# A change to a kernel

A Trainium2 kernel in raw Bass. Each change is traced through the code before it is run; then its result is given, and at the end why.

## The inputs

From the reference program:

~~~python
kernel_name = 'mk_gnn_resnorm_d2_gnn_r8_1b3ecb'
~~~

The reference program's inputs, by name, type and shape:

~~~text
x: float32 [6250, 256]
src: int32 [200000]
dst: int32 [200000]
edge_weight: float32 [200000]
node_vec: float32 [6250]
L0_gnn_gat_w: float32 [256, 256]
L0_gnn_gat_a_src: float32 [4, 64]
L0_gnn_gat_a_tgt: float32 [4, 64]
L0_gnn_gat_b: float32 [256]
L0_gnn_ln_local_g: float32 [256]
L0_gnn_ln_local_b: float32 [256]
L0_gnn_ln_global_g: float32 [256]
L0_gnn_ln_global_b: float32 [256]
L0_gnn_ln2_g: float32 [256]
L0_gnn_ln2_b: float32 [256]
L0_gnn_in_proj_w: float32 [512, 256]
L0_gnn_conv_w: float32 [256, 4]
L0_gnn_conv_b: float32 [256]
L0_gnn_x_proj_w: float32 [48, 256]
L0_gnn_dt_proj_w: float32 [256, 16]
L0_gnn_dt_proj_b: float32 [256]
L0_gnn_A_log: float32 [256, 16]
L0_gnn_D_param: float32 [256]
L0_gnn_out_proj_w: float32 [256, 256]
L0_gnn_wl: float32 [256, 256]
L0_gnn_wg: float32 [256, 256]
L0_gnn_ff1_w: float32 [512, 256]
L0_gnn_ff1_b: float32 [512]
L0_gnn_ff2_w: float32 [256, 512]
L0_gnn_ff2_b: float32 [256]
L1_gnn_W: float32 [256, 256]
L1_gnn_b: float32 [256]
L1_gnn_gamma: float32 [256]
L1_gnn_beta: float32 [256]
~~~

## The kernel

This version passes the check below. Parts that the changes do not touch are left out, as marked.

~~~python
from contextlib import ExitStack
import concourse.bass as bass
from concourse import mybir
F32 = mybir.dt.float32
BF16 = mybir.dt.bfloat16
I32 = mybir.dt.int32
ALU = mybir.AluOpType
ACT = mybir.ActivationFunctionType
AX = mybir.AxisListType
N, E, D = 6250, 200000, 256
HEADS, HD = 4, 64
TP = 125
TILES = N // TP
KB = 8
EDGES_SB = KB * TP
NSB = E // EDGES_SB
W = 48
NA = N + W + 6
ROW = D + HEADS
DSTATE, DCONV, DTR = 16, 4, 16
CH = 500
CT = CH // TP
NCH = -(-N // CH)
NP = NCH * CH
HI, LO = 98, 64
NHIST = HI * LO
SPLITS = 3
EPS = 1e-5
NEG = -3.0e38
class Link:
    def __init__(self, eng, sem):
        self.eng, self.sem, self.n = eng, sem, 0
# ... lines 33 to 36 left out
    def restart(self):
        self.eng.sem_clear(self.sem)
        self.n = 0
# ... lines 40 to 42 left out
    def sb(self, name, shape, dt=F32):
        return self.stack.enter_context(self.nc.sbuf_tensor(self.prefix + name, shape, dt))
    def ps(self, name, shape, dt=F32):
        return self.stack.enter_context(self.nc.psum_tensor(self.prefix + name, shape, dt))
    def sem(self, name):
        self.sems.append(self.nc.alloc_semaphore(self.prefix + name))
        return self.sems[-1]
# ... lines 50 to 52 left out
def rsqrt(v, link, out, value, half, square):
    MAGIC, STEPS = float(0x5F3759DF), 3
    link(v.tensor_scalar(out.bitcast(I32), value.bitcast(I32), 1, None, ALU.logical_shift_right))
    v.tensor_scalar(half, value, -0.5, None, ALU.mult)
    link(v.tensor_scalar(out.bitcast(I32), out.bitcast(I32), -1.0, MAGIC, ALU.mult, ALU.add))
    for _ in range(STEPS):
        link(v.tensor_tensor(square, out, out, ALU.mult))
        link(v.tensor_tensor(square, square, half, ALU.mult))
        link(v.scalar_tensor_tensor(out, square, 1.5, out, ALU.add, ALU.mult))
def tables_block(nc, A, S, K):
    G = 5
    GN = G * TP
    HC = 16
    HSTEPS = E // TP // HC
    with ExitStack() as stack:
        M = Parts(nc, stack, "tab_")
# ... lines 69 to 95 left out
        const_in, weights_in, dst_in, src_in = (M.sem(n) for n in ("const_in", "weights_in", "dst_in", "src_in"))
# ... lines 97 to 104 left out
        link_v, pad_ready, pad_out = M.sem("link_v"), M.sem("pad_ready"), M.sem("pad_out")
# ... lines 106 to 121 left out
                def step(i, last):
                    for par in range(2):
                        sp.wait_ge(proj_copied, i * (2 * G) + (par + 1) * G)
                        sp.dma_start(rows_dram[bass.ds(i * 2 + par, 1)].rearrange("a p j c -> (a p) j c"),
                                     rows[:, par, :, 0:ROW]).then_inc(rows_out[par], 16)
                        sp.wait_ge(rows_maxed, i * 2 + par + 1)
                        sp.dma_start(scores_dram[bass.ds(i * 2 + par, 1)].rearrange("a p j c -> (a p) j c"),
                                     split[:, par].rearrange("p j s h -> p j (s h)")).then_inc(scores_out[par], 16)
                        if not last:
                            sp.dma_start(xt[:, par], xT[:, :, bass.ds((i * 2 + par + 2) * GN, GN)]).then_inc(xt_in[par], 16)
# ... lines 132 to 163 left out
                def step(i, first):
                    for par in range(2):
                        pe.wait_ge(xt_in[par], (i + 1) * 16)
                        for j in range(G):
                            if not (first and par == 0):
                                pe.wait_ge(proj_copied, i * (2 * G) + (par - 1) * G + j + 1)
                            for k in range(2):
                                last = nc.tensor.matmul(psr[j][:, :], xt[:, par, k, j * TP:(j + 1) * TP], waug[:, k],
                                                        start=(k == 0), stop=(k == 1))
                            last.then_inc(proj_done, 1)
# ... lines 174 to 194 left out
                def step(i, first):
                    for par in range(2):
                        if not first:
                            act.wait_ge(rows_out[par], i * 16)
                            act.wait_ge(scores_out[par], i * 16)
                            act.wait_ge(rows_maxed, i * 2 + par - 1)
                        for j in range(G):
                            act.wait_ge(proj_done, i * (2 * G) + par * G + j + 1)
                            act.copy(rows[:, par, j], psr[j][:, :]).then_inc(proj_copied, 1)
# ... lines 204 to 261 left out
def ranks_block(nc, A, S, K):
    PADT = (NP - N) // TP
    with ExitStack() as stack:
        M = Parts(nc, stack, "rank_")
# ... lines 266 to 268 left out
        x_in, z_ready, z_out, rank_ready, scattered, link_v = (
            M.sem(n) for n in ("x_in", "z_ready", "z_out", "rank_ready", "scattered", "link_v"))
# ... lines 271 to 292 left out
def mamba_block(nc, A, S, K):
    ODD = [1.0 / 13, 1.0 / 11, 1.0 / 9, 1.0 / 7, 1.0 / 5, 1.0 / 3]
    with ExitStack() as stack:
        M = Parts(nc, stack, "mam_")
# ... lines 297 to 319 left out
        pos = M.sb("pos", [128, 2, CH])
# ... lines 321 to 335 left out
        params_in, x_in, x_turned, xT_ready = (M.sem(n) for n in ("params_in", "x_in", "x_turned", "xT_ready"))
# ... lines 337 to 342 left out
        y_ready, out_done, out_copied, stored = (M.sem(n) for n in ("y_ready", "out_done", "out_copied", "stored"))
        a_ready, history, init_ready, link_v, link_a = (M.sem(n) for n in ("a_ready", "history", "init_ready", "link_v", "link_a"))
        with nc.Block() as block:
            @block.sync
            def _(sp):
# ... lines 348 to 353 left out
                ys = S.ys.rearrange("(c j p) f -> c p j f", j=CT, p=TP)
                sp.dma_start(xr[:, :, :], xs[0]).then_inc(x_in, 16)
                def step(c, last):
                    if not last:
                        sp.wait_ge(x_turned, c + 1)
                        sp.dma_start(xr[:, :, :], xs[bass.ds(c + 1, 1)].rearrange("a p j f -> (a p) j f")).then_inc(x_in, 16)
                    sp.wait_ge(out_copied, (c + 1) * CT)
                    sp.dma_start(ys[bass.ds(c, 1)].rearrange("a p j f -> (a p) j f"), yrows[:, :, :]).then_inc(stored, 16)
# ... lines 362 to 534 left out
def edge_pass(nc, A, S, K, weighted):
# ... lines 536 to 543 left out
    with ExitStack() as stack:
        M = Parts(nc, stack, "gat_" if weighted else "gcn_")
# ... lines 546 to 554 left out
        psT = [M.ps(f"psT{i}", [128, 512]) for i in range(2)]
        if weighted:
# ... lines 557 to 568 left out
            emax = M.sb("emax", [TP, KB, HEADS])
# ... lines 570 to 589 left out
        link_v, ticks, credited = M.sem("link_v"), M.sem("ticks"), M.sem("credited")
        key_parts_in, key_ready, key_out, keys_in, col_done, col_copied = (
            M.sem(n) for n in ("key_parts_in", "key_ready", "key_out", "keys_in", "col_done", "col_copied"))
        rows_used = weighed if weighted else summed
        def in_rounds(eng, before, step, after):
            turns = eng.value_load(K.rounds[0:1, 0:1], min_val=1, max_val=-(-N // W))
# ... lines 596 to 607 left out
        def hold(eng, sem, value):
            eng.wait_ge(sem, value)
            eng.sem_inc(ticks, 1)
        with nc.Block() as block:
            @block.sync
            def _(sp):
                if weighted:
                    sp.dma_start(degrow[:, :], S.deg[0:N].rearrange("(t p) -> t p", p=TP)).then_inc(key_parts_in, 16)
                    sp.dma_start(noise[:, :], A.node_vec.rearrange("(t p) -> t p", p=TP)).then_inc(key_parts_in, 16)
                    sp.dma_start(tri[:, :], A.tri).then_inc(key_parts_in, 16)
# ... lines 618 to 625 left out
                def step(m, q, u):
                    s = q * 4 + u
                    n = m * 4 + u
                    hold(sp, summed, DONE(n - 4))
                    sp.dma_start(src[:, u], A.src_cols[bass.ds(s, 1)].rearrange("a p k -> (a p) k")).then_inc(src_in[u], 16)
                    sp.dma_start(dst[:, u], A.dst_cols[bass.ds(s, 1)].rearrange("a p k -> (a p) k")).then_inc(dst_in[u], 16)
                    if weighted:
                        hold(sp, b_done, DONE(n - 2))
                        at = sp.value_load(base_i[0:1, bass.ds(s, 1)], min_val=0, max_val=N)
                        sp.dma_start(dstrow[:, u % 2], A.dst[bass.ds(s * EDGES_SB, EDGES_SB)].partition_broadcast(W)
                                     ).then_inc(dstrow_in[u % 2], 16)
                        sp.dma_start(tscore[:, u % 2], S.stgt[bass.ds(at, W), :]).then_inc(tscore_in[u % 2], 16)
                in_rounds(sp, before, step, nothing)
                if weighted:
                    sp.wait_ge(emax_ready, 1)
                    sp.dma_start(S.emax.rearrange("(p a) -> p a", a=1), emax1[:, :]).then_inc(emax_out, 16)
                    sp.wait_ge(emax_out, 16)
                    sp.dma_start(emaxall[:, :], S.emax.partition_broadcast(TP)).then_inc(emax_in, 16)
            @block.gpsimd
            def _(pool):
                pool.wait_ge(credited, 1)
                def step(m, q, u):
                    s = q * 4 + u
                    hold(pool, src_in[u], (m + 1) * 16)
                    hold(pool, rows_used, DONE(m * 4 + u - 4))
                    for k in range(KB):
                        pool.indirect_dma_start(rows[:, u, k, :], None, table,
                                                bass.IndirectOffsetOnAxis(ap=src[:, u, k:k + 1], axis=0)).then_inc(rows_in[u], 16)
                in_rounds(pool, nothing, step, nothing)
            @block.tensor
            def _(pe):
                if weighted:
                    pe.wait_ge(key_ready, 1)
                    nc.tensor.transpose(psT[0][0:TP, 0:TILES], keyrow[:, :],
                                        K.ident[0:TILES, 0:TILES]).then_inc(col_done, 1)
# ... lines 661 to 699 left out
            def _(act):
                if weighted:
                    act.wait_ge(col_done, 1)
                    act.copy(keycol[:, :], psT[0][0:TP, 0:TILES]).then_inc(col_copied, 1)
                act.wait_ge(credited, 1)
                def copy_sums(n, u):
                    act.wait_ge(summed, DONE(n))
                    act.wait_ge(turned, DONE(n - 2))
                    act.copy(part[:, u % 2], psA[u % 2][:, 0:cols]).then_inc(copied, 1)
                def step(m, q, u):
                    n = m * 4 + u
                    if weighted:
                        act.wait_ge(scored, DONE(n))
                        act.wait_ge(summed, DONE(n - 2))
                        act.activation(wrows[:, u % 2, :, D:ROW], expo[:, u % 2], ACT.Exp).then_inc(w_ready, 1)
                    if not (isinstance(q, int) and q == 0 and u == 0):
                        copy_sums(n - 1, (u - 1) % 4)
# ... lines 717 to 720 left out
            def _(v):
# ... lines 722 to 767 left out
                def scores(m, s, u):
# ... lines 769 to 779 left out
                    v.tensor_tensor(expo[:, u % 2], score[:, :, :], bound[:, :, :], ALU.subtract).then_inc(scored, 1)
                    link(v.tensor_tensor(masked[:, :, :], score[:, :, :], outside[:, u].unsqueeze(2).to_broadcast([TP, KB, HEADS]), ALU.add))
                    link(v.tensor_tensor(emax[:, :, :], emax[:, :, :], masked[:, :, :], ALU.max))
                def window(s):
                    return v.value_load(base_i[0:1, bass.ds(s, 1)], min_val=0, max_val=N)
                def add_sums(m, u, at):
                    n = m * 4 + u
                    hold(v, turned, DONE(n))
                    there = K.sums[:, :, bass.ds(at, W)]
                    if weighted:
                        v.tensor_tensor(K.den[:, bass.ds(at, W)], K.den[:, bass.ds(at, W)], psT[u % 2][0:HEADS + 1, 2 * W:3 * W], ALU.add)
                    v.tensor_tensor(there, there, psT[u % 2][:, 0:2 * W].rearrange("p (k w) -> p k w", k=2), ALU.add).then_inc(added, 1)
                    hold(v, added, DONE(n))
                def weigh(m, s, u):
                    v.wait_ge(w_ready, DONE(m * 4 + u))
                    v.tensor_tensor(wrows[:, u % 2, :, 0:D].rearrange("p k (h f) -> p k h f", h=HEADS),
                                    rows[:, u, :, 0:D].rearrange("p k (h f) -> p k h f", h=HEADS),
                                    wrows[:, u % 2, :, D:ROW].unsqueeze(3).to_broadcast([TP, KB, HEADS, HD]), ALU.mult).then_inc(weighed, 1)
                def before(r):
                    link.restart()
                    select(r * QUADS, 0, 0)
                    select(r * QUADS, 1, 1)
                    if weighted:
                        hold(v, keys_in, (r + 1) * 16)
                def step(m, q, u):
                    s = q * 4 + u
                    known = isinstance(s, int)
                    if u == 0:
                        link.restart()
                    if weighted:
                        scores(m, s, u)
                    if not (known and s >= NSB - 2):
                        select(m + (u + 2) // 4, s + 2, (u + 2) % 4)
                    if weighted:
                        weigh(m, s, u)
                    at = None if known and s == 0 else window(s - 1)
                    if weighted:
                        rank_piece(q, u)
                    if at is not None:
                        add_sums(m - (1 if u == 0 else 0), (u - 1) % 4, at)
                    if known and s == NSB - 1:
                        add_sums(m, u, window(s))
                def after(r):
                    link.restart()
                    link(v.tensor_scalar(base[:, :], base[:, :], float(W), float(N), ALU.add, ALU.min))
                    v.tensor_copy(base_i[:, :], base[0:1, :]).then_inc(base_ready, 1)
                in_rounds(v, before, step, after)
                if weighted:
                    link.restart()
                    v.tensor_reduce(emax1[:, :], emax[:, :, :], axis=AX.XY, op=ALU.max).then_inc(emax_ready, 1)
                    v.wait_ge(emax_in, 16)
                    link(v.tensor_reduce(K.emax[:, :], emaxall[:, :], axis=AX.X, op=ALU.max))
        M.close()
def nodes_block(nc, A, S, K):
# ... lines 834 to 839 stand in the diff
        ff1 = M.sb("ff1", [128, 2, 2 * D])
# ... lines 841 to 867 stand in the diff
        var, rstd, half, square = (M.sb(n, [TP, G]) for n in ("var", "rstd", "half", "square"))
        psR = M.ps("psR", [TP, G, 512])
        psT = M.ps("psT", [128, 2, 512])
# ... lines 871 to 892 stand in the diff
                for t, a in ((wgate[:, 0:2], A.wlT), (wgate[:, 2:4], A.wgT), (ff1[:, :, :], A.ff1_wT), (ff2[:, :, :], A.ff2_wT)):
# ... lines 894 to 997 stand in the diff
                v.wait_ge(weights_in, 96)
                def vec(n):
                    return vecs[:, n].unsqueeze(1).to_broadcast([TP, G, D])
                def layer_norm(out, t, gain=None, shift=None, signal=None):
                    for j in range(G):
                        last = v.bn_stats(stats[:, j], t[:, j])
                    link(last)
                    for j in range(G):
                        last = v.bn_aggr(mv[:, j], stats[:, j])
                    link(last)
                    link(v.tensor_scalar(var[:, :], mv[:, :, 1], EPS, None, ALU.add))
                    rsqrt(v, link, rstd[:, :], var[:, :], half[:, :], square[:, :])
                    for j in range(G):
# ... lines 1011 to 1063 stand in the diff
    CHUNKS = N // CN
    with ExitStack() as stack:
        M = Parts(nc, stack, "out_")
        w = M.sb("w", [128, 2, D])
        vec = M.sb("vec", [128, 3, 2])
        dinv = M.sb("dinv", [128, N])
        g = M.sb("g", [128, 2, CN])
        o = M.sb("o", [128, 2, N])
        stats = M.sb("stats", [128, 2, CHUNKS, 6])
        mv = M.sb("mv", [128, 2, 2])
        gain = M.sb("gain", [128, 2])
        shift = M.sb("shift", [128, 2])
        act_o = M.sb("act_o", [128, 2, CN])
        x1 = M.sb("x1", [TP, 2, D])
        res = M.sb("res", [TP, 2, D])
        stat1 = M.sb("stat1", [TP, 2, 6])
        mv1 = M.sb("mv1", [TP, 2, 2])
        y = M.sb("y", [TP, 2, D])
        var, half, square = (M.sb(n, [128, 2]) for n in ("var", "half", "square"))
        rstd = M.sb("rstd", [TP, 2])
        psO = M.ps("psO", [128, 2, 512])
        psT = M.ps("psT", [TP, 2, 512])
        weights_in, dinv_in, g_ready, o_done, scaled, o_ready = (M.sem(n) for n in ("weights_in", "dinv_in", "g_ready", "o_done", "scaled", "o_ready"))
        norm_ready, relu_ready, turned, x1_in, y_ready, stored = (M.sem(n) for n in ("norm_ready", "relu_ready", "turned", "x1_in", "y_ready", "stored"))
        stat_ready, link_v, link_a, ticks = (M.sem(n) for n in ("stat_ready", "link_v", "link_a", "ticks"))
        def hold(eng, sem, value):
            eng.wait_ge(sem, value)
            eng.sem_inc(ticks, 1)
        def chunks(eng, step):
            step(0, True)
            with eng.Fori(1, CHUNKS) as c:
                step(c, False)
        def by_chunk(dram, c):
            return dram.rearrange("(g j p) c -> g p j c", j=2, p=TP)[bass.ds(c, 1)].rearrange("a p j c -> (a p) j c")
        with nc.Block() as block:
            @block.sync
            def _(sp):
                sp.dma_start(w[:, :, :], A.gcn_w.rearrange("(k p) n -> p k n", p=128)).then_inc(weights_in, 16)
                sp.dma_start(vec[:, :, :], A.colvecs).then_inc(weights_in, 16)
                sp.dma_start(dinv[:, :], S.dinv.partition_broadcast(128)).then_inc(dinv_in, 16)
                def step(c, first):
                    if not first:
                        hold(sp, y_ready, c)
                    sp.dma_start(x1[:, :, :], by_chunk(S.x1, c)).then_inc(x1_in, 16)
                    hold(sp, y_ready, c + 1)
                    sp.dma_start(by_chunk(out, c), y[:, :, :]).then_inc(stored, 16)
                chunks(sp, step)
                sp.wait_ge(stored, 16 * CHUNKS)
            @block.tensor
            def _(pe):
                pe.wait_ge(weights_in, 32)
                def product(c, first):
                    if not first:
# ... lines 1117 to 1122 left out
                def turn(c, first):
                    hold(pe, relu_ready, c + 1)
                    if not first:
                        hold(pe, y_ready, c)
                    for j in range(2):
                        for k in range(2):
                            last = nc.tensor.transpose(psT[:, j, k * 128:(k + 1) * 128], act_o[:, k, j * TP:(j + 1) * TP], K.ident[:, :])
                    last.then_inc(turned, 1)
# ... lines 1131 to 1133 left out
            def _(act):
                def bias(c, first):
# ... lines 1136 to 1139 left out
                def relu(c, first):
# ... lines 1141 to 1144 left out
                    last.then_inc(relu_ready, 1)
                act.wait_ge(weights_in, 32)
# ... lines 1147 to 1150 left out
            def _(v):
                link = Link(v, link_v)
                v.wait_ge(dinv_in, 16)
                def scale(c, first):
                    v.wait_ge(o_done, c + 1)
                    v.tensor_tensor(o[:, :, bass.ds(c * CN, CN)], psO[:, :, 0:CN],
                                    dinv[:, bass.ds(c * CN, CN)].unsqueeze(1).to_broadcast([128, 2, CN]), ALU.mult).then_inc(scaled, 1)
# ... lines 1158 to 1170 left out
                v.tensor_tensor(shift[:, :], vec[:, 2], shift[:, :], ALU.subtract).then_inc(norm_ready, 1)
                link.restart()
                def last_norm(c, first):
# ... lines 1174 to 1185 left out
                    if not first:
                        v.wait_ge(stored, c * 16)
# ... lines 1188 to 1192 left out
def build(nc, A, out):
    S, K = Named(), Named()
    S.proj = nc.dram_tensor("proj_rows", (N, ROW), F32).ap()
    S.stgt = nc.dram_tensor("target_scores", (NA, SPLITS * HEADS), BF16).ap()
    S.smax = nc.dram_tensor("source_maxima", (TP * HEADS,), F32).ap()
    S.low = nc.dram_tensor("window_lows", (NSB,), F32).ap()
    S.span = nc.dram_tensor("superblock_widths", (NSB,), F32).ap()
    S.deg = nc.dram_tensor("out_degrees", (NHIST,), F32).ap()
    S.key = nc.dram_tensor("keys", (N,), F32).ap()
    S.rank = nc.dram_tensor("ranks", (N,), I32).ap()
    S.xs = nc.dram_tensor("ordered_rows", (NP, D), F32).ap()
    S.ys = nc.dram_tensor("mamba_rows", (NP, D), F32).ap()
    S.x1 = nc.dram_tensor("x1_rows", (N, D), F32).ap()
    S.x1d = nc.dram_tensor("x1_scaled_rows", (N, D), F32).ap()
    S.dinv = nc.dram_tensor("degree_scales", (N,), F32).ap()
    S.emax = nc.dram_tensor("score_maxima", (TP,), F32).ap()
    with ExitStack() as stack:
        P = Parts(nc, stack, "")
        K.ident = P.sb("ident", [128, 128])
        K.iota = P.sb("iota", [128, 128])
        K.pidx = P.sb("pidx", [128, 1])
        K.steps = P.sb("steps", [1, 132])
        K.low = P.sb("low", [128, NSB])
        K.smax = P.sb("smax", [TP, HEADS])
        K.rounds = P.sb("rounds", [1, 1], I32)
        K.rank = P.sb("rank", [TP, TILES], I32)
        K.smaller = P.sb("smaller", [TP, 4 * TILES])
        K.ties = P.sb("ties", [TP, TILES])
        K.sums = P.sb("sums", [128, 2, NA])
        K.den = P.sb("den", [HEADS + 1, NA])
        K.emax = P.sb("emax", [TP, 1])
# ... lines 1224 to 1232 left out
def layout(inputs):
# ... lines 1234 to 1241 left out
    halves = lambda a: np.ascontiguousarray(a.reshape(2, 128, -1).transpose(1, 0, 2))
# ... lines 1243 to 1273 left out
~~~

## The check

Each version is built for the chip and then run in the instruction-level simulator with its race detector on. The run must end, and the outputs must be finite and agree with the reference within bounds. A version can fail by a data race, a semaphore race, a deadlock, NaN or inf, wrong values, a read of memory that it has not written, or a refusal by the build. The simulator fills memory that was never written with NaN and refuses most reads of bytes that still belong to an earlier tile. The race detector takes semaphore waits and drains, with what follows from them, as order. Queue order serves between TensorE's matmuls and transposes, except in the row-tile case below; on another engine it does not order a compute instruction's write after an earlier compute instruction's read, whatever the distance. It also counts as data races, when nothing orders them, two engines on one PSUM bank and 32-partition quadrant, reads included; two matmuls from different row tiles of one tiling mode into one bank and quadrant; and two Pool instructions in which different Q7 cores both read or both write the same 16 partitions, the cores being counted from each operand's start partition. A wait on an engine's compute instruction covers its earlier compute instructions. Most reads of SBUF or PSUM bytes last written under another tensor's name are refused, padding included.

## Change 1, to the kernel above

~~~diff
--- before.py
+++ after.py
@@ -834,6 +834,9 @@
     G = 2
     GN = G * TP
     GROUPS = N // GN
+    ENTER, MIX, FEED, LEAVE = range(4)
+    TURNS = GROUPS + LEAVE
+    assert TURNS % 4 == 0
     with ExitStack() as stack:
         M = Parts(nc, stack, "node_")
         wgate = M.sb("wgate", [128, 4, D])
@@ -841,27 +844,27 @@
         ff2 = M.sb("ff2", [128, 4, D])
         ff1_b = M.sb("ff1_b", [128, 4])
         vecs = M.sb("vecs", [TP, 8, D])
-        x = M.sb("x", [TP, G, D])
-        ym = M.sb("ym", [TP, G, D])
-        tsc = M.sb("tsc", [TP, G, SPLITS, HEADS], BF16)
-        rank = M.sb("rank", [TP, G], I32)
+        x = M.sb("x", [TP, 4, G, D])
+        ym = M.sb("ym", [TP, 2, G, D])
+        tsc = M.sb("tsc", [TP, 2, G, SPLITS, HEADS], BF16)
+        rank = M.sb("rank", [TP, 2, G], I32)
         sumsT = M.sb("sumsT", [128, 2, GN])
         denT = M.sb("denT", [HEADS + 1, GN])
         eps_e = M.sb("eps_e", [TP, G, HEADS])
         den = M.sb("den", [TP, G, HEADS])
-        count = M.sb("count", [TP, G])
-        dinv = M.sb("dinv", [TP, G])
+        dinv = M.sb("dinv", [TP, 4, G])
         pre = M.sb("pre", [TP, G, D])
         low = M.sb("low", [TP, G, D])
         pos = M.sb("pos", [TP, G, D])
-        hl = M.sb("hl", [TP, G, D])
-        ha = M.sb("ha", [TP, G, D])
+        hl = M.sb("hl", [TP, 2, G, D])
+        ha = M.sb("ha", [TP, 2, G, D])
         gate = M.sb("gate", [TP, G, D])
-        h = M.sb("h", [TP, G, D])
+        h = M.sb("h", [TP, 2, G, D])
         f = M.sb("f", [TP, G, D])
-        x1 = M.sb("x1", [TP, G, D])
-        x1d = M.sb("x1d", [TP, G, D])
-        hT = M.sb("hT", [128, 4, GN])
+        x1 = M.sb("x1", [TP, 2, G, D])
+        x1d = M.sb("x1d", [TP, 2, G, D])
+        gT = M.sb("gT", [128, 4, GN])
+        hT = M.sb("hT", [128, 2, GN])
         rT = M.sb("rT", [128, 4, GN])
         stats = M.sb("stats", [TP, G, 6])
         mv = M.sb("mv", [TP, G, 2])
@@ -871,22 +874,36 @@
         psG = M.ps("psG", [TP, G, 512])
         psF = M.ps("psF", [128, 2, 512])
         GAT_B, LL_G, LL_B, LG_G, LG_B, L2_G, L2_B, FF2_B = range(8)
-        weights_in, x_in, rank_ready, ym_in = (M.sem(n) for n in ("weights_in", "x_in", "rank_ready", "ym_in"))
-        slices_ready, rows_turned, bound_ready, eps_ready = (M.sem(n) for n in ("slices_ready", "rows_turned", "bound_ready", "eps_ready"))
-        pre_ready, elu_ready, normed, hT_done, hT_ready = (M.sem(n) for n in ("pre_ready", "elu_ready", "normed", "hT_done", "hT_ready"))
+        weights_in, rank_ready = (M.sem(n) for n in ("weights_in", "rank_ready"))
+        stored = [M.sem(f"stored{i}") for i in range(2)]
+        x_in = [M.sem(f"x_in{i}") for i in range(4)]
+        tsc_in = [M.sem(f"tsc_in{i}") for i in range(2)]
+        ym_in = [M.sem(f"ym_in{i}") for i in range(2)]
+        slices_ready, rows_turned, bound_ready, eps_ready, rows_used = (
+            M.sem(n) for n in ("slices_ready", "rows_turned", "bound_ready", "eps_ready", "rows_used"))
+        pre_ready, elu_ready, normed, g_turned, g_copied = (M.sem(n) for n in ("pre_ready", "elu_ready", "normed", "g_turned", "g_copied"))
         gate_done, gate_ready, h_ready, h_turned, h_copied = (M.sem(n) for n in ("gate_done", "gate_ready", "h_ready", "h_turned", "h_copied"))
-        ff1_done, relu_ready, ff2_done, x1_ready, x1_turned, x1_copied = (M.sem(n) for n in (
-            "ff1_done", "relu_ready", "ff2_done", "x1_ready", "x1_turned", "x1_copied"))
-        stored, link_v, link_a, ticks, sums_taken = (M.sem(n) for n in ("stored", "link_v", "link_a", "ticks", "sums_taken"))
+        ff1_done, relu_ready, ff2_done, ff2_used, x1_ready, x1_turned, x1_copied = (M.sem(n) for n in (
+            "ff1_done", "relu_ready", "ff2_done", "ff2_used", "x1_ready", "x1_turned", "x1_copied"))
+        link_v, link_a, ticks = (M.sem(n) for n in ("link_v", "link_a", "ticks"))
         def hold(eng, sem, value):
             eng.wait_ge(sem, value)
             eng.sem_inc(ticks, 1)
-        def groups(eng, step):
-            step(0, True)
-            with eng.Fori(1, GROUPS) as g:
-                step(g, False)
-        def by_group(dram):
-            return dram.rearrange("(g j p) c -> g p j c", j=G, p=TP)
+        def turns(eng, turn):
+            def run(i, u):
+                known = isinstance(i, int)
+                turn(i, u, lambda lag: not known or 0 <= i - lag < GROUPS)
+            for u in range(4):
+                run(u, u)
+            with eng.Fori(1, TURNS // 4 - 1) as q:
+                for u in range(4):
+                    run(q * 4 + u, u)
+            for u in range(4):
+                run(TURNS - 4 + u, u)
+        def by_group(dram, g):
+            return dram.rearrange("(g j p) c -> g p j c", j=G, p=TP)[bass.ds(g, 1)].rearrange("a p j c -> (a p) j c")
+        def later(i, n):
+            return not isinstance(i, int) or i >= n
         with nc.Block() as block:
             @block.sync
             def _(sp):
@@ -894,104 +911,153 @@
                     sp.dma_start(t, a.rearrange("(k p) n -> p k n", p=128)).then_inc(weights_in, 16)
                 sp.dma_start(ff1_b[:, :], A.ff1_b).then_inc(weights_in, 16)
                 sp.dma_start(vecs[:, :, :], A.rowvecs.partition_broadcast(TP)).then_inc(weights_in, 16)
-                def step(g, first):
-                    if not first:
-                        hold(sp, x1_ready, g)
-                    sp.dma_start(x[:, :, :], by_group(A.x)[bass.ds(g, 1)].rearrange("a p j c -> (a p) j c")).then_inc(x_in, 16)
-                    sp.dma_start(tsc[:, :, :, :].rearrange("p j s h -> p j (s h)"), by_group(S.stgt[0:N])[bass.ds(g, 1)].rearrange("a p j c -> (a p) j c")).then_inc(x_in, 16)
-                    hold(sp, x1_ready, g + 1)
-                    sp.dma_start(by_group(S.x1)[bass.ds(g, 1)].rearrange("a p j c -> (a p) j c"), x1[:, :, :]).then_inc(stored, 16)
-                    sp.dma_start(by_group(S.x1d)[bass.ds(g, 1)].rearrange("a p j c -> (a p) j c"), x1d[:, :, :]).then_inc(stored, 16)
-                    with nc.allow_non_contiguous_dma(reason="one value a node"):
-                        sp.dma_start(by_group(S.dinv.rearrange("(n c) -> n c", c=1))[bass.ds(g, 1)].rearrange("a p j c -> (a p) j c"),
-                                     dinv[:, :].unsqueeze(2)).then_inc(stored, 16)
-                groups(sp, step)
-                sp.wait_ge(stored, 48 * GROUPS)
+                def load(g, u):
+                    sp.dma_start(x[:, u], by_group(A.x, g)).then_inc(x_in[u], 16)
+                    sp.dma_start(tsc[:, u % 2].rearrange("p j s h -> p j (s h)"), by_group(S.stgt[0:N], g)).then_inc(tsc_in[u % 2], 16)
+                load(0, 0)
+                def turn(i, u, on):
+                    if on(ENTER) and not (isinstance(i, int) and i + 1 >= GROUPS):
+                        if later(i, 1):
+                            hold(sp, bound_ready, i)
+                        if later(i, 3):
+                            hold(sp, x1_ready, i - 2)
+                        load(i + 1, (u + 1) % 4)
+                    if on(FEED):
+                        g = i - FEED
+                        hold(sp, x1_ready, g + 1)
+                        sp.dma_start(by_group(S.x1, g), x1[:, u % 2]).then_inc(stored[(u - FEED) % 2], 16)
+                        sp.dma_start(by_group(S.x1d, g), x1d[:, u % 2]).then_inc(stored[(u - FEED) % 2], 16)
+                        with nc.allow_non_contiguous_dma(reason="one value a node"):
+                            sp.dma_start(by_group(S.dinv.rearrange("(n c) -> n c", c=1), g),
+                                         dinv[:, (u - FEED) % 4].unsqueeze(2)).then_inc(stored[(u - FEED) % 2], 16)
+                turns(sp, turn)
+                sp.wait_ge(stored[0], 48 * ((GROUPS + 1) // 2))
+                sp.wait_ge(stored[1], 48 * (GROUPS // 2))
             @block.gpsimd
             def _(pool):
-                def step(g, first):
-                    if not first:
-                        hold(pool, x1_ready, g)
-                    pool.tensor_copy(rank[:, :], K.rank[:, bass.ds(g * G, G)]).then_inc(rank_ready, 1)
-                    hold(pool, rank_ready, g + 1)
-                    for j in range(G):
-                        pool.indirect_dma_start(ym[:, j, :], None, S.ys, bass.IndirectOffsetOnAxis(ap=rank[:, j:j + 1], axis=0)).then_inc(ym_in, 16)
-                groups(pool, step)
+                def turn(i, u, on):
+                    if on(ENTER):
+                        if later(i, 2):
+                            hold(pool, rows_used, i - 1)
+                        pool.tensor_copy(rank[:, u % 2], K.rank[:, bass.ds(i * G, G)]).then_inc(rank_ready, 1)
+                        hold(pool, rank_ready, i + 1)
+                        for j in range(G):
+                            pool.indirect_dma_start(ym[:, u % 2, j, :], None, S.ys,
+                                                    bass.IndirectOffsetOnAxis(ap=rank[:, u % 2, j:j + 1], axis=0)).then_inc(ym_in[u % 2], 16)
+                turns(pool, turn)
             @block.tensor
             def _(pe):
                 pe.wait_ge(weights_in, 96)
-                def step(g, first):
-                    hold(pe, slices_ready, g + 1)
-                    if not first:
-                        pe.wait_ge(x1_copied, g)
-                    for j in range(G):
-                        for half in range(2):
-                            nc.tensor.transpose(psR[:, j, half * 128:(half + 1) * 128], sumsT[:, half, j * TP:(j + 1) * TP], K.ident[:, :])
-                        last = nc.tensor.transpose(psR[:, j, D:D + HEADS + 1], denT[:, j * TP:(j + 1) * TP], K.ident[0:HEADS + 1, 0:HEADS + 1])
-                    last.then_inc(rows_turned, 1)
-                    hold(pe, normed, g + 1)
-                    for j in range(G):
-                        for k in range(4):
-                            row = (hl, ha)[k // 2][:, j, (k % 2) * 128:(k % 2 + 1) * 128]
-                            last = nc.tensor.transpose(psT[:, k // 2, (k % 2) * GN + j * TP:(k % 2) * GN + (j + 1) * TP], row, K.ident[0:TP, 0:TP])
-                    last.then_inc(hT_done, 1)
-                    hold(pe, hT_ready, g + 1)
-                    for j in range(G):
-                        for k in range(4):
-                            last = nc.tensor.matmul(psG[:, j, 0:D], hT[:, k, j * TP:(j + 1) * TP], wgate[:, k], start=(k == 0), stop=(k == 3))
-                    last.then_inc(gate_done, 1)
-                    hold(pe, h_ready, g + 1)
-                    for j in range(G):
-                        for k in range(2):
-                            last = nc.tensor.transpose(psT[:, 0, k * GN + j * TP:k * GN + (j + 1) * TP], h[:, j, k * 128:(k + 1) * 128], K.ident[0:TP, 0:TP])
-                    last.then_inc(h_turned, 1)
-                    hold(pe, h_copied, g + 1)
-                    for m in range(4):
-                        for k in range(2):
-                            last = nc.tensor.matmul(psF[:, m // 2, (m % 2) * GN:(m % 2 + 1) * GN], ff1[:, k, m * 128:(m + 1) * 128], hT[:, k],
-                                                    start=(k == 0), stop=(k == 1))
-                    last.then_inc(ff1_done, 1)
-                    hold(pe, relu_ready, g + 1)
-                    for j in range(G):
-                        for k in range(4):
-                            last = nc.tensor.matmul(psG[:, j, 0:D], rT[:, k, j * TP:(j + 1) * TP], ff2[:, k], start=(k == 0), stop=(k == 3))
-                    last.then_inc(ff2_done, 1)
-                    hold(pe, x1_ready, g + 1)
-                    for j in range(G):
-                        for k in range(2):
-                            last = nc.tensor.transpose(psT[:, 0, k * GN + j * TP:k * GN + (j + 1) * TP], x1d[:, j, k * 128:(k + 1) * 128], K.ident[0:TP, 0:TP])
-                    last.then_inc(x1_turned, 1)
-                groups(pe, step)
+                small = K.ident[0:TP, 0:TP]
+                def turn(i, u, on):
+                    if on(ENTER):
+                        hold(pe, slices_ready, i + 1)
+                        if later(i, 1):
+                            hold(pe, rows_used, i)
+                        for j in range(G):
+                            for k in range(2):
+                                nc.tensor.transpose(psR[:, j, k * 128:(k + 1) * 128], sumsT[:, k, j * TP:(j + 1) * TP], K.ident[:, :])
+                            last = nc.tensor.transpose(psR[:, j, D:D + HEADS + 1], denT[:, j * TP:(j + 1) * TP], K.ident[0:HEADS + 1, 0:HEADS + 1])
+                        last.then_inc(rows_turned, 1)
+                    if on(MIX):
+                        s = (u - MIX) % 2
+                        hold(pe, normed, i - MIX + 1)
+                        if later(i, LEAVE + 1):
+                            hold(pe, x1_copied, i - LEAVE)
+                        for j in range(G):
+                            for k in range(4):
+                                row = (hl, ha)[k // 2][:, s, j, (k % 2) * 128:(k % 2 + 1) * 128]
+                                last = nc.tensor.transpose(psT[:, k // 2, (k % 2) * GN + j * TP:(k % 2) * GN + (j + 1) * TP], row, small)
+                        last.then_inc(g_turned, 1)
+                        hold(pe, g_copied, i - MIX + 1)
+                        if later(i, FEED + 1):
+                            hold(pe, ff2_used, i - FEED)
+                        for j in range(G):
+                            for k in range(4):
+                                last = nc.tensor.matmul(psG[:, j, 0:D], gT[:, k, j * TP:(j + 1) * TP], wgate[:, k], start=(k == 0), stop=(k == 3))
+                        last.then_inc(gate_done, 1)
+                    if on(FEED):
+                        g = i - FEED
+                        s = (u - FEED) % 2
+                        hold(pe, h_ready, g + 1)
+                        for j in range(G):
+                            for k in range(2):
+                                last = nc.tensor.transpose(psT[:, 0, k * GN + j * TP:k * GN + (j + 1) * TP], h[:, s, j, k * 128:(k + 1) * 128], small)
+                        last.then_inc(h_turned, 1)
+                        hold(pe, h_copied, g + 1)
+                        for m in range(4):
+                            for k in range(2):
+                                last = nc.tensor.matmul(psF[:, m // 2, (m % 2) * GN:(m % 2 + 1) * GN], ff1[:, k, m * 128:(m + 1) * 128], hT[:, k],
+                                                        start=(k == 0), stop=(k == 1))
+                        last.then_inc(ff1_done, 1)
+                        hold(pe, relu_ready, g + 1)
+                        if on(MIX):
+                            hold(pe, gate_ready, i - MIX + 1)
+                        else:
+                            hold(pe, ff2_used, g)
+                        for j in range(G):
+                            for k in range(4):
+                                last = nc.tensor.matmul(psG[:, j, 0:D], rT[:, k, j * TP:(j + 1) * TP], ff2[:, k], start=(k == 0), stop=(k == 3))
+                        last.then_inc(ff2_done, 1)
+                    if on(LEAVE):
+                        g = i - LEAVE
+                        s = (u - LEAVE) % 2
+                        hold(pe, x1_ready, g + 1)
+                        if on(FEED):
+                            hold(pe, h_copied, i - FEED + 1)
+                        for j in range(G):
+                            for k in range(2):
+                                last = nc.tensor.transpose(psT[:, 1, k * GN + j * TP:k * GN + (j + 1) * TP], x1d[:, s, j, k * 128:(k + 1) * 128], small)
+                        last.then_inc(x1_turned, 1)
+                turns(pe, turn)
             @block.scalar
             def _(act):
                 link = Link(act, link_a)
                 halves = lambda t: t.rearrange("p (k n) -> p k n", k=2)
                 act.wait_ge(weights_in, 96)
-                def step(g, first):
-                    link.restart()
+                def slices(g, first):
+                    if not first:
+                        hold(act, rows_turned, g)
                     act.copy(sumsT[:, :, :], K.sums[:, :, bass.ds(g * GN, GN)])
                     act.copy(denT[:, :], K.den[:, bass.ds(g * GN, GN)]).then_inc(slices_ready, 1)
-                    act.wait_ge(bound_ready, g + 1)
-                    act.activation(eps_e[:, :, :], den[:, :, :], ACT.Exp, scale=-1.0, bias=K.emax[:, 0:1]).then_inc(eps_ready, 1)
-                    act.wait_ge(pre_ready, g + 1)
-                    act.activation(pos[:, :, :], pre[:, :, :], ACT.Relu)
-                    act.activation(low[:, :, :], low[:, :, :], ACT.Exp).then_inc(elu_ready, 1)
-                    act.wait_ge(hT_done, g + 1)
-                    for kk in range(2):
-                        last = act.copy(hT[:, 2 * kk:2 * kk + 2], halves(psT[:, kk, 0:2 * GN]))
-                    last.then_inc(hT_ready, 1)
-                    act.wait_ge(gate_done, g + 1)
-                    link(act.activation(gate[:, :, :], psG[:, :, 0:D], ACT.Exp, scale=-1.0))
-                    act.activation(gate[:, :, :], gate[:, :, :], ACT.Copy, bias=1.0).then_inc(gate_ready, 1)
-                    act.wait_ge(h_turned, g + 1)
-                    act.copy(hT[:, 0:2], halves(psT[:, 0, 0:2 * GN])).then_inc(h_copied, 1)
-                    act.wait_ge(ff1_done, g + 1)
-                    for m in range(4):
-                        last = act.activation(rT[:, m], psF[:, m // 2, (m % 2) * GN:(m % 2 + 1) * GN], ACT.Relu, bias=ff1_b[:, m:m + 1])
-                    last.then_inc(relu_ready, 1)
-                    hold(act, x1_turned, g + 1)
-                    act.copy(K.sums[:, :, bass.ds(g * GN, GN)], halves(psT[:, 0, 0:2 * GN])).then_inc(x1_copied, 1)
-                groups(act, step)
+                slices(0, True)
+                def turn(i, u, on):
+                    if u == 0:
+                        link.restart()
+                    if on(MIX):
+                        g = i - MIX
+                        act.wait_ge(g_turned, g + 1)
+                        for k in range(2):
+                            last = act.copy(gT[:, 2 * k:2 * k + 2], halves(psT[:, k, 0:2 * GN]))
+                        last.then_inc(g_copied, 1)
+                    if on(ENTER):
+                        act.wait_ge(bound_ready, i + 1)
+                        act.activation(eps_e[:, :, :], den[:, :, :], ACT.Exp, scale=-1.0, bias=K.emax[:, 0:1]).then_inc(eps_ready, 1)
+                        if not (isinstance(i, int) and i + 1 >= GROUPS):
+                            slices(i + 1, False)
+                    if on(MIX):
+                        g = i - MIX
+                        act.wait_ge(gate_done, g + 1)
+                        if later(i, 2):
+                            act.wait_ge(h_ready, g)
+                        act.activation(gate[:, :, :], psG[:, :, 0:D], ACT.Tanh, scale=0.5).then_inc(gate_ready, 1)
+                    if on(ENTER):
+                        act.wait_ge(pre_ready, i + 1)
+                        act.activation(pos[:, :, :], pre[:, :, :], ACT.Relu)
+                        act.activation(low[:, :, :], low[:, :, :], ACT.Exp).then_inc(elu_ready, 1)
+                    if on(FEED):
+                        g = i - FEED
+                        act.wait_ge(h_turned, g + 1)
+                        act.copy(hT[:, :, :], halves(psT[:, 0, 0:2 * GN])).then_inc(h_copied, 1)
+                        act.wait_ge(ff1_done, g + 1)
+                        for m in range(4):
+                            last = act.activation(rT[:, m], psF[:, m // 2, (m % 2) * GN:(m % 2 + 1) * GN], ACT.Relu, bias=ff1_b[:, m:m + 1])
+                        last.then_inc(relu_ready, 1)
+                    if on(LEAVE):
+                        g = i - LEAVE
+                        hold(act, x1_turned, g + 1)
+                        act.copy(K.sums[:, :, bass.ds(g * GN, GN)], halves(psT[:, 1, 0:2 * GN])).then_inc(x1_copied, 1)
+                turns(act, turn)
             @block.vector
             def _(v):
                 link = Link(v, link_v)
@@ -1011,53 +1077,70 @@
                         last = v.tensor_scalar(out[:, j], t[:, j], mv[:, j, 0:1], rstd[:, j:j + 1], ALU.subtract, ALU.mult)
                     link(last)
                     if gain is not None:
-                        link(v.tensor_tensor(out[:, :, :], out[:, :, :], vec(gain), ALU.mult))
-                        last = v.tensor_tensor(out[:, :, :], out[:, :, :], vec(shift), ALU.add)
+                        link(v.tensor_tensor(out, out, vec(gain), ALU.mult))
+                        last = v.tensor_tensor(out, out, vec(shift), ALU.add)
                         last.then_inc(signal, 1) if signal is not None else link(last)
-                def step(g, first):
-                    link.restart()
-                    v.wait_ge(x_in, (g + 1) * 32)
-                    link(v.tensor_reduce(den[:, :, :], tsc[:, :, :, :].rearrange("p j s h -> p j h s"), axis=AX.X, op=ALU.add))
-                    link(v.tensor_tensor(den[:, :, :], den[:, :, :], K.smax[:, :].unsqueeze(1).to_broadcast([TP, G, HEADS]), ALU.add))
-                    v.scalar_tensor_tensor(den[:, :, :], den[:, :, :], 0.2, den[:, :, :], ALU.mult, ALU.max).then_inc(bound_ready, 1)
-                    v.wait_ge(ym_in, (g + 1) * 16 * G)
-                    link(v.tensor_tensor(ha[:, :, :], x[:, :, :], ym[:, :, :], ALU.add))
-                    layer_norm(ha, ha, LG_G, LG_B)
-                    v.wait_ge(rows_turned, g + 1)
-                    v.wait_ge(eps_ready, g + 1)
-                    if not first:
-                        v.wait_ge(stored, g * 48)
-                    link(v.scalar_tensor_tensor(den[:, :, :], eps_e[:, :, :], 1e-16, psR[:, :, D:D + HEADS], ALU.mult, ALU.add))
-                    link(v.tensor_scalar(var[:, :], psR[:, :, D + HEADS], 1.0, None, ALU.add))
-                    rsqrt(v, link, dinv[:, :], var[:, :], half[:, :], square[:, :])
-                    link(v.tensor_scalar(den[:, :, :], den[:, :, :], 1e-37, None, ALU.max))
-                    link(v.reciprocal(den[:, :, :], den[:, :, :]))
-                    link(v.tensor_tensor(pre[:, :, :].rearrange("p j (h f) -> p j h f", h=HEADS),
-                                         psR[:, :, 0:D].rearrange("p j (h f) -> p j h f", h=HEADS),
-                                         den[:, :, :].unsqueeze(3).to_broadcast([TP, G, HEADS, HD]), ALU.mult))
-                    link(v.tensor_tensor(pre[:, :, :], pre[:, :, :], x[:, :, :], ALU.add))
-                    link(v.tensor_tensor(pre[:, :, :], pre[:, :, :], vec(GAT_B), ALU.add))
-                    v.tensor_scalar(low[:, :, :], pre[:, :, :], 0.0, None, ALU.min).then_inc(pre_ready, 1)
-                    v.wait_ge(elu_ready, g + 1)
-                    link(v.scalar_tensor_tensor(hl[:, :, :], low[:, :, :], -1.0, pos[:, :, :], ALU.add, ALU.add))
-                    layer_norm(hl, hl, LL_G, LL_B, normed)
-                    v.wait_ge(normed, g + 1)
-                    link(v.tensor_tensor(h[:, :, :], hl[:, :, :], ha[:, :, :], ALU.subtract))
-                    v.wait_ge(gate_ready, g + 1)
-                    link(v.reciprocal(gate[:, :, :], gate[:, :, :]))
-                    link(v.tensor_tensor(h[:, :, :], h[:, :, :], gate[:, :, :], ALU.mult))
-                    v.tensor_tensor(h[:, :, :], h[:, :, :], ha[:, :, :], ALU.add).then_inc(h_ready, 1)
-                    v.wait_ge(h_ready, g + 1)
-                    link(v.tensor_tensor(x1[:, :, :], h[:, :, :], vec(FF2_B), ALU.add))
-                    v.wait_ge(ff2_done, g + 1)
-                    link(v.tensor_tensor(f[:, :, :], x1[:, :, :], psG[:, :, 0:D], ALU.add))
-                    layer_norm(f, f, L2_G, L2_B)
-                    link(v.tensor_tensor(f[:, :, :], f[:, :, :], x[:, :, :], ALU.add))
-                    layer_norm(x1, f)
-                    for j in range(G):
-                        last = v.tensor_scalar(x1d[:, j], x1[:, j], dinv[:, j:j + 1], None, ALU.mult)
-                    last.then_inc(x1_ready, 1)
-                groups(v, step)
+                def turn(i, u, on):
+                    if u == 0:
+                        link.restart()
+                    if on(ENTER):
+                        xg, hag, hlg = x[:, u], ha[:, u % 2], hl[:, u % 2]
+                        hold(v, x_in[u], (i - u + 4) * 4)
+                        hold(v, tsc_in[u % 2], (i - u % 2 + 2) * 8)
+                        if later(i, 2):
+                            hold(v, g_turned, i - 1)
+                        link(v.tensor_reduce(den[:, :, :], tsc[:, u % 2].rearrange("p j s h -> p j h s"), axis=AX.X, op=ALU.add))
+                        link(v.tensor_tensor(den[:, :, :], den[:, :, :], K.smax[:, :].unsqueeze(1).to_broadcast([TP, G, HEADS]), ALU.add))
+                        v.scalar_tensor_tensor(den[:, :, :], den[:, :, :], 0.2, den[:, :, :], ALU.mult, ALU.max).then_inc(bound_ready, 1)
+                        v.wait_ge(ym_in[u % 2], (i - u % 2 + 2) * 8 * G)
+                        link(v.tensor_tensor(hag, xg, ym[:, u % 2], ALU.add))
+                        layer_norm(hag, hag, LG_G, LG_B)
+                        hold(v, rows_turned, i + 1)
+                        hold(v, eps_ready, i + 1)
+                        if later(i, 4):
+                            hold(v, stored[u % 2], (i - u % 2 - 2) * 24)
+                        link(v.scalar_tensor_tensor(den[:, :, :], eps_e[:, :, :], 1e-16, psR[:, :, D:D + HEADS], ALU.mult, ALU.add))
+                        link(v.tensor_scalar(var[:, :], psR[:, :, D + HEADS], 1.0, None, ALU.add))
+                        rsqrt(v, link, dinv[:, u], var[:, :], half[:, :], square[:, :])
+                        link(v.tensor_scalar(den[:, :, :], den[:, :, :], 1e-37, None, ALU.max))
+                        link(v.reciprocal(den[:, :, :], den[:, :, :]))
+                        v.tensor_tensor(pre[:, :, :].rearrange("p j (h f) -> p j h f", h=HEADS),
+                                        psR[:, :, 0:D].rearrange("p j (h f) -> p j h f", h=HEADS),
+                                        den[:, :, :].unsqueeze(3).to_broadcast([TP, G, HEADS, HD]), ALU.mult).then_inc(rows_used, 1)
+                        hold(v, rows_used, i + 1)
+                        link(v.tensor_tensor(pre[:, :, :], pre[:, :, :], xg, ALU.add))
+                        link(v.tensor_tensor(pre[:, :, :], pre[:, :, :], vec(GAT_B), ALU.add))
+                        v.tensor_scalar(low[:, :, :], pre[:, :, :], 0.0, None, ALU.min).then_inc(pre_ready, 1)
+                    if on(MIX):
+                        s = (u - MIX) % 2
+                        if later(i, MIX + 2):
+                            hold(v, h_turned, i - MIX - 1)
+                        link(v.tensor_tensor(h[:, s], hl[:, s], ha[:, s], ALU.subtract))
+                        hold(v, gate_ready, i - MIX + 1)
+                        link(v.scalar_tensor_tensor(h[:, s], gate[:, :, :], 1.0, h[:, s], ALU.add, ALU.mult))
+                        v.scalar_tensor_tensor(h[:, s], h[:, s], 0.5, ha[:, s], ALU.mult, ALU.add).then_inc(h_ready, 1)
+                    if on(ENTER):
+                        hold(v, elu_ready, i + 1)
+                        link(v.scalar_tensor_tensor(hlg, low[:, :, :], -1.0, pos[:, :, :], ALU.add, ALU.add))
+                        layer_norm(hlg, hlg, LL_G, LL_B, normed)
+                    if on(FEED):
+                        g = i - FEED
+                        s = (u - FEED) % 2
+                        if later(i, FEED + 2):
+                            hold(v, stored[s], (g - s) * 24)
+                            hold(v, x1_turned, g - 1)
+                        hold(v, h_ready, g + 1)
+                        link(v.tensor_tensor(f[:, :, :], h[:, s], vec(FF2_B), ALU.add))
+                        hold(v, ff2_done, g + 1)
+                        v.tensor_tensor(f[:, :, :], f[:, :, :], psG[:, :, 0:D], ALU.add).then_inc(ff2_used, 1)
+                        hold(v, ff2_used, g + 1)
+                        layer_norm(f[:, :, :], f[:, :, :], L2_G, L2_B)
+                        link(v.tensor_tensor(f[:, :, :], f[:, :, :], x[:, (u - FEED) % 4], ALU.add))
+                        layer_norm(x1[:, s], f[:, :, :])
+                        for j in range(G):
+                            last = v.tensor_scalar(x1d[:, s, j], x1[:, s, j], dinv[:, (u - FEED) % 4, j:j + 1], None, ALU.mult)
+                        last.then_inc(x1_ready, 1)
+                turns(v, turn)
         M.close()
 def output_block(nc, A, S, K, out):
     CN = 2 * TP
~~~

### Trace

1. Hunks in order.
- Constants: `ENTER, MIX, FEED, LEAVE = range(4)`, `TURNS = GROUPS + LEAVE`.
- Buffers: x and dinv get four slots; ym, tsc, rank, hl, ha, h, x1 and x1d get two. hT splits into gT and hT, and count goes. PSUM psR, psT, psG and psF keep two banks each.
- Semaphores: x_in[4], tsc_in[2], ym_in[2] and stored[2]; rows_used, ff2_used, g_turned and g_copied are new.
- `turns` replaces `groups`; `by_group` and `later` are helpers.
- sync: loads one group ahead, stores in FEED.
- gpsimd: double-buffered gather.
- tensor: four stages a turn; x1d transposes move to psT bank 1.
- scalar: slices one group ahead; gate becomes Tanh; x1 copies read psT bank 1.
- layer_norm takes access patterns; the vector body is split into stages.

2. Loop bounds. GN = 250, GROUPS = 25, TURNS = 28, so the assert holds. Turns 0-3 are static, `Fori(1, 6)` covers 4-23, and 24-27 are static. In the dynamic turns every stage holds a group from 1 to 23, so `not known` is right there. ENTER is on for 0-24, MIX 1-25, FEED 2-26 and LEAVE 3-27.

3. DMA counts.
- `hold(v, x_in[u], (i - u + 4) * 4)` gives 16 at turn 0, 32 at turn 4.
- tsc: `(i - u % 2 + 2) * 8` gives 16 at turns 0 and 1, 32 at 2. ym gives 32 for two gathers.
- stored at turn 4, ENTER: (4-0-2)*24 = 48, group 0. FEED g=3: (3-1)*24 = 48, group 1. The final waits are 48*13 and 48*12.

Could a later DMA fill an earlier count? The next load on one x_in needs x1_ready of the old group, the next gather needs rows_used, and the next store needs x1_ready after the vector engine has held stored. All counts are exact.

4. Slot reuse in SBUF. At turn i sync loads i+1 into x slot (i+1)%4, which held group i-3; `hold(sp, x1_ready, i - 2)` covers that group's FEED. tsc of group i-1 is covered by bound_ready i. At turn i, ha and hl overwrite group i-2: the transposes are covered by g_turned i-1, and the vector engine's own MIX reads by later linked instructions. h is covered by h_turned i-2. x1 and x1d in FEED are covered by stored and `hold(v, x1_turned, g - 1)`; dinv by stored for group i-4. No open reuse here.

5. Gate arithmetic. sigmoid(y) = 0.5*(tanh(y/2)+1). The code forms (gate+1)*(hl-ha), then times 0.5 plus ha. This equals the old gated mix. Tanh and Exp are both ScalarE functions, and reads of PSUM are legal for it.

6. Is there a cycle at a middle turn, say 10? PE ENTER needs slices_ready 11 (scalar turn 9) and rows_used 10 (vector turn 9). PE MIX needs normed 10 (vector turn 9) and x1_copied 7 (scalar turn 9). Scalar then copies gT, makes eps, and after rows_turned 11 makes slices. Vector reaches pre_ready, gets gate_ready, finishes h, gets elu_ready, then waits for ff2_done 9, for which PE FEED needs h_ready 9 from vector turn 9. Sync's load of group 10 precedes its FEED hold in turn 9. Every dependency points back, so the turn advances.

7. psR and psG. psR is rewritten after rows_used i. For psG, the gate product waits for ff2_used i-2, the FEED product for gate_ready i, or at turn 26 for ff2_used 24. psF is rewritten after relu_ready, held in the preceding turn. These close, the edge at turn 26 included.

8. psT bank 0. MIX, then FEED write it; scalar reads it in the gT and hT copies. `hold(pe, g_copied, i - MIX + 1)` and `hold(pe, h_copied, g + 1)` separate each write from the previous read. At turn 26 MIX is off, and the reads of turn 25 were already held. Nothing open.

9. psT bank 1. MIX writes k=2,3 and LEAVE writes x1d; scalar reads it in the gT copy and in `act.copy(K.sums[...], halves(psT[:, 1, 0:2 * GN])).then_inc(x1_copied, 1)`. LEAVE at turn i needs the x1 copy of group i-4, i.e. x1_copied i-3. The only wait on that semaphore is inside MIX: `hold(pe, x1_copied, i - LEAVE)`, value i-3. For turns 4-25 MIX is on, so that serves. Turns 26 and 27 need their own check.

10. Turn 26. MIX is off. LEAVE g=23 must follow scalar's copy of group 22, issued in scalar turn 25. FEED is on: `if on(FEED): hold(pe, h_copied, i - FEED + 1)` waits for 25, which scalar increments in turn 26 after that copy. A wait on a compute instruction covers earlier compute instructions of its engine, so turn 26 is ordered.

11. Turn 27. MIX: 0 <= 26 < 25 is false. FEED: 0 <= 25 < 25 is false. So neither x1_copied nor h_copied is waited for. PE runs only `hold(pe, x1_ready, 25)` and four transposes into psT[:, 1] for group 24. Scalar's copy of group 23 from that bank belongs to its turn 26 LEAVE, after x1_turned 24.

Does x1_ready 25 imply that copy? Vector FEED g=24 waits for stored[0] at 576, x1_turned 23, h_ready 25, ff2_done 25 and its own ff2_used. ff2_done 25 comes from PE after relu_ready 25, which scalar increments before its turn 26 LEAVE. x1_turned 23 is a PE increment for group 22. stored is fed by sync, which waits only for vector's semaphores. No path passes through x1_copied 24 or any scalar instruction after the copy.

12. Thus PE writes psT bank 1, partitions 0-127, with no order after the scalar read of that bank. In time the vector norms likely delay x1_ready past the copy, but nothing enforces it. The Trainium skill's PSUM page says two engines on one bank and quadrant must be kept apart by semaphore. The detector takes order from waits, so timing luck does not serve.

13. Remaining places. gT is rewritten after gate_done of the prior turn; hT and rT after PE waits that cover the earlier matmuls. gate waits for h_ready g. K.sums of group g is read by slices long before its LEAVE write, linked through PE. SBUF growth is about 20 KiB. All new slots are written before being read.

14. Weighing: values, counts and progress come out right, and the sole fault is in the drain of the pipeline, at turn 27. It does not depend on schedule as far as ordering goes. The forecast is a data race on psT bank 1 between the last x1d transposes and scalar's copy of group 23.

Verdict before the run: it fails with a data race (chance of passing: 8 in 100).

### Result

The version failed with a data race.

~~~text
PsumBankConflict: PSUM bank conflict (core 0): PE WRITE(node_psT) and the earlier Activation READ(node_psT) both use PSUM bank 3, partitions 0-31, and nothing orders them: the earlier instruction is Activation instruction #1491 and engine PE is only synchronized with Activation instructions through #1490.
Prior Instruction I-5390 : ACT TensorCopy out=[dt.float32@sums_set+5750:[[12608, 128], [6304, 2], [1, 250]]] in=[dt.float32@node_psT_set+512:[[1024, 128], [1, 500]]]  update:S[node_x1_copied]++1
Current Instruction I-5083 :  PE Matmult out=[dt.float32@node_psT_set+512:[[1024, 128], [1, 125]]] in=[dt.float32@ident_set:[[128, 125], [1, 125]], dt.float32@node_x1d_set:[[1024, 125], [1, 128]]] start_tensor_calc=True stop_tensor_calc=True is_transpose=True tile_size=(128, 128) tile_position=(0, 0) 
~~~

## Trying a fix

Step 11 found this fault. The message's sums_set+5750 is group 23, node_psT_set+512 is psT bank 1 (PSUM bank 3), and Activation #1491 is the copy; PE, synchronized only through #1490, starts group 24's transposes at turn 27 without waiting for x1_copied 24.

~~~diff
--- before.py
+++ after.py
@@ -1006,4 +1006,6 @@
                         if on(FEED):
                             hold(pe, h_copied, i - FEED + 1)
+                        else:
+                            hold(pe, x1_copied, g)
                         for j in range(G):
                             for k in range(2):
~~~

The new branch runs only at turn 27, where g is 24. The 24th x1_copied is scalar's copy of group 23, which depends on PE's turn 26 transposes, so the wait is met and closes no cycle. The 25th increment follows x1_turned 25, hence the wait, so there is no semaphore race. No buffer grows. The remaining risk is a second fault that the first hid; the other final-turn counts, ff2_used 24 and h_copied 25, hold. Chance of passing: 92 in 100.

The patched version passed the check.

The pass confirms that the wait at turn 27 orders group 24's transposes after the copy of group 23, and that the build, the outputs and the drain hold in the simulator; the patched version was not run on a chip. The patch cures the fault. It gives up only the unordered overlap of those two accesses and leaves the rest of the change's pipeline as it was. The printed code shows no other place to mend.

## Why change 1 failed

The rule is in the message and the Trainium skill's PSUM page: two engines on one bank and quadrant need a semaphore between them. Before the change, every group after the first had `pe.wait_ge(x1_copied, g)` ahead of its first transposes.

On a chip (not run) overlap would raise `PSUM_COLLISION`; two layer norms likely delay the transposes past the copy, so harm is unsettled.

The trace in hindsight. The forecast was right, and step 11 decided it. The pass of the patched version settles, in the simulator, the doubts over progress, slot reuse, the gate arithmetic and the space total that step 13 did not form. Step 12's timing remark is a guess that no run shows.

To carry over. When a loop is turned into a software pipeline with stages switched off at the end, check each drain turn for a buffer or PSUM bank whose only reuse wait sits inside a stage that is already off.
